# A change to a kernel

A Trainium2 kernel in raw Bass. Each change is traced through the code before it is run; then its result is given, and at the end why.

## The inputs

From the reference program:

~~~python
kernel_name = 'mk_recurrent_d2_jaxref_r4_be57a7'
~~~

The reference program's inputs, by name, type and shape:

~~~text
L0_attn_x: float32 [2, 2048, 256]
L0_attn_Wq: float32 [256, 256]
L0_attn_Wk: float32 [256, 256]
L0_attn_Wv: float32 [256, 256]
L0_attn_Wo: float32 [256, 256]
L0_ffn_router_w: float32 [256, 8]
L0_ffn_w1: float32 [8, 256, 1024]
L0_ffn_w2: float32 [8, 1024, 256]
L1_attn_W_qkv: float32 [256, 3072]
L1_attn_W_out: float32 [1024, 256]
L1_ffn_Wr: float32 [8, 256]
L1_ffn_We: float32 [8, 256, 256]
~~~

## The kernel

This version passes the check below. Parts that the changes do not touch are left out, as marked.

~~~python
from contextlib import ExitStack
import concourse.bass as bass
from concourse import mybir
F32 = mybir.dt.float32
BF16 = mybir.dt.bfloat16
F32R = mybir.dt.float32r
U32 = mybir.dt.uint32
I32 = mybir.dt.int32
ALU = mybir.AluOpType
ACT = mybir.ActivationFunctionType
X = mybir.AxisListType.X
P = 128
B, S, D = 2, 2048, 256
T = B * S
NT = T // P
CH = 512
TC = CH // P
# ... lines 18 to 22 left out
NEG = -1e30
HD = D // H
# ... lines 25 to 28 left out
GH = 4
HG = H // GH
KT = S // P
QC = S // CH
QR = 3 * HD
MR = QR + 2
HALF = P // 2
PARTS = ((0, 0), (0, 1), (1, 0))
DH = 64
J = H * DH
CAP1 = int(S * 2 / E * 1.5) + 1
def wait(eng, sem, value):
    if isinstance(value, int) and value <= 0:
        return
    eng.wait_ge(sem, value)
# ... lines 44 to 49 left out
class Chain:
    def __init__(self, eng, sem):
        self.eng, self.sem, self.base, self.k = eng, sem, 0, 0
    def link(self, ins):
        self.k += 1
        ins.then_inc(self.sem, 1)
        self.eng.wait_ge(self.sem, self.base + self.k)
class Stage:
    def __init__(self, nc, ctx, prefix=""):
        self.nc, self.ctx, self.prefix = nc, ctx, prefix
    def sb(self, name, shape, dt=F32):
        return self.ctx.enter_context(self.nc.sbuf_tensor(self.prefix + name, shape, dt))
    def ps(self, name, shape, dt=F32):
        return self.ctx.enter_context(self.nc.psum_tensor(self.prefix + name, shape, dt))
    def sem(self, name):
        return self.ctx.enter_context(self.nc.semaphore(self.prefix + name))
def build_constants(nc, keep):
    with ExitStack() as ctx:
        st = Stage(nc, ctx, "c_")
# ... lines 69 to 71 left out
        def _(pool):
            ch = Chain(pool, pool_step)
            ch.link(pool.memset(keep["identity"][:, :], 0.0))
            ch.link(pool.affine_select(out=keep["identity"][:, :], in_=keep["identity"][:, :], compare_op=ALU.not_equal,
                                       fill=1.0, base=0, pattern=[[-1, P]], channel_multiplier=1))
            ch.link(pool.tensor_copy(keep["identity16"][:, :], keep["identity"][:, :]))
            ch.link(pool.memset(keep["ones16"][:, :], 1.0))
            ch.link(pool.affine_select(out=keep["before16"][:, :], in_=keep["ones16"][:, :], compare_op=ALU.is_gt,
                                       fill=0.0, base=0, pattern=[[1, P]], channel_multiplier=-1))
            ch.link(pool.memset(keep["zero16"][:, :], 0.0))
            ch.link(pool.iota(keep["expert"][:, :, :], pattern=[[1, E], [0, NT]], base=0, channel_multiplier=0,
                              allow_small_or_imprecise_dtypes=True))
            ch.link(pool.iota(keep["expert8"][:, :, :], pattern=[[1, E], [0, NT]], base=E, channel_multiplier=0,
                              allow_small_or_imprecise_dtypes=True))
            for half, low_base in ((0, -HALF), (1, 0)):
                for part, base in ((slice(0, P), low_base), (slice(0, HALF), HALF * half)):
                    ch.link(pool.memset(keep["turn_halves"][part, half, :], 0.0))
                    ch.link(pool.affine_select(out=keep["turn_halves"][part, half, :], in_=keep["turn_halves"][part, half, :],
                                               compare_op=ALU.not_equal, fill=1.0, base=base, pattern=[[-1, P]],
                                               channel_multiplier=1))
# ... lines 92 to 100 stand in the diff
                v = keep[name][:, :, :].rearrange("p e (b t) -> p (e b) t", t=span)
                ch.link(pool.memset(v[:, :, 0:1], 0.0))
def first_max(vec, ch, keep, logits, out_max, equal, first, onehot):
    ch.link(vec.tensor_reduce(out_max, logits.rearrange("p e t -> p t e"), X, ALU.max))
    ch.link(vec.tensor_tensor(equal, logits, out_max.unsqueeze(1).to_broadcast([P, E, NT]), ALU.is_equal))
    ch.link(vec.scalar_tensor_tensor(out=equal, in0=equal, scalar=-float(E), in1=keep["expert8"][:, :, :],
                                     op0=ALU.mult, op1=ALU.add))
    ch.link(vec.tensor_reduce(first, equal.rearrange("p e t -> p t e"), X, ALU.min))
    ch.link(vec.tensor_tensor(onehot, keep["expert"][:, :, :], first.unsqueeze(1).to_broadcast([P, E, NT]), ALU.is_equal))
def places(vec, ch, keep, running, tile_before, tile_total, total, scanned, place):
    flat = "p e t -> p (e t)"
    ch.link(vec.tensor_copy(total, tile_total.rearrange("p (e t) -> p e t", e=E)))
    ch.link(vec.tensor_tensor_scan(scanned.rearrange(flat), keep[running][:, :, :].rearrange(flat), total.rearrange(flat),
                                   0.0, ALU.mult, ALU.add))
    ch.link(vec.tensor_tensor(scanned, scanned, total, ALU.subtract))
    ch.link(vec.tensor_tensor(place, scanned, tile_before.rearrange("p (e t) -> p e t", e=E), ALU.add))
# ... lines 117 to 131 left out
def inverse_root(vec, ch, out, value, half):
    ch.link(vec.tensor_scalar(value, value, EPS, None, ALU.add))
    ch.link(vec.tensor_scalar(half.bitcast(I32), value.bitcast(I32), 1, None, ALU.logical_shift_right))
    ch.link(vec.tensor_scalar(out.bitcast(I32), half.bitcast(I32), -1.0, float(0x5F3759DF), ALU.mult, ALU.add))
    for _ in range(3):
        ch.link(vec.scalar_tensor_tensor(out=half, in0=out, scalar=-0.5, in1=out, op0=ALU.mult, op1=ALU.mult))
        ch.link(vec.tensor_tensor(half, half, value, ALU.mult))
        ch.link(vec.scalar_tensor_tensor(out=out, in0=half, scalar=1.5, in1=out, op0=ALU.add, op1=ALU.mult))
ROOT_STEPS = 12
NORM_STEPS = ROOT_STEPS + 3
def layer_norm(vec, ch, src, dst, stats, mv, var, half, rstd, spare, before_write):
    for t in range(TC):
        ins = vec.bn_stats(stats[:, t, :], src[:, t, :])
    ch.link(ins)
    vec.memset(spare, 0.0)
    for t in range(TC):
        ins = vec.bn_aggr(mv[:, t, :], stats[:, t, :])
    ch.link(ins)
    ch.link(vec.tensor_copy(var, mv[:, :, 1]))
    inverse_root(vec, ch, rstd, var, half)
    before_write()
    for t in range(TC):
        ins = vec.tensor_scalar(dst[:, t, :], src[:, t, :], mv[:, t, 0:1], rstd[:, t:t + 1], ALU.subtract, ALU.mult)
    return ins
def stage_project(nc, io, keep, dram):
    with ExitStack() as ctx:
        st = Stage(nc, ctx, "p_")
# ... lines 159 to 166 left out
        half = st.sb("half", [P, 2, TC])
# ... lines 168 to 172 left out
        spare = st.sb("spare", [P, 1])
# ... lines 174 to 210 left out
        def _(sp):
# ... lines 212 to 220 left out
            def load_again(c, u):
                at = snap(sp, c * CH)
# ... lines 223 to 225 left out
            def store(c, u):
                at = snap(sp, c * CH)
# ... lines 228 to 248 left out
        def _(vec):
            vec.memset(keep["zero"][:, :], 0.0)
            ch = Chain(vec, dve_step)
            def split_weights():
                vec.wait_ge(weights_landed, 64)
                for n, (hi, lo, src) in enumerate(((wqk_r[0][:, :, :, :], wqk_r[1][:, :, :, :], wqk[:, :, :, :]),
# ... lines 255 to 257 left out
                    low_part(vec, lo, src, hi).then_inc(weights_split, 1)
            def normalise(c, n, u):
# ... lines 260 to 264 left out
                layer_norm(vec, ch, xin[:, u, :, :], xn[:, u, :, :], stats[:, u, :, :], mv[:, u, :, :], var[:, u, :],
                           half[:, u, :], rstd[:, u, :], spare[:, :], before_write).then_inc(xn_ready, 1)
# ... lines 267 to 308 left out
        def _(act):
# ... lines 310 to 333 left out
            act.activation(expd[:, :, :], shifted[:, :, :], ACT.Exp).then_inc(exp_ready, 1)
# ... lines 335 to 367 left out
def attention_steps():
    maxima, ends = [], []
    for c in range(QC):
        for g in range(GH // 2):
# ... lines 372 to 379 left out
    whole = sum(cost(u) for u in maxima)
    lead, at = 0, 0
    while at < LEAD * whole:
        at += cost(maxima[lead])
        lead += 1
    def flow(lo, hi, dg):
        for n in range(lo, hi):
            yield ("A", dg, *maxima[n])
            if n + 1 in ends:
                c = ends.index(n + 1)
                yield ("M", dg, c)
                yield ("MT", dg, c)
    def weave(ahead):
        pairs = [(c, j) for c in range(QC) for j in range(TC * (c + 1))]
        total = sum(width(*p) for p in pairs) * GH // 2
        ahead, steps, done, ahead_done, late = list(ahead), [], 0, 0, []
        def advance():
            nonlocal ahead_done
            while ahead and ahead_done * total < done * whole:
                u = ahead.pop(0)
                if u[0] == "A":
                    ahead_done += cost(u[2:])
                if u[0] == "MT":
                    late.append([u, 3])
                else:
                    steps.append(u)
        for n, (c, j) in enumerate(pairs):
            for g in range(GH // 2):
                steps.append(("S", c, j, g))
# ... lines 409 to 412 left out
                while late and late[0][1] <= 0:
                    steps.append(late.pop(0)[0])
            if n:
                pc, pj = pairs[n - 1]
                steps.append(("PV", pc, pj))
                if pj == TC * (pc + 1) - 1:
                    steps.append(("COPY", pc))
                    late.append([("O", pc), 3])
        c, j = pairs[-1]
        steps += ahead + [u for u, _ in late] + [("PV", c, j), ("COPY", c), ("O", c)]
        return steps
# ... lines 424 to 437 stand in the diff
    n_loads = q_loads * QC + k_loads
    M = GH * TC
    M_LANDED = 4 * 16
    with ExitStack() as ctx:
        st = Stage(nc, ctx, "a_")
        qa = [st.sb(f"qa{u}", [P, QC, GH // 2, CH], F32R) for u in range(2)]
        kb = [st.sb(f"kb{u}", [P, GH // 2, S], F32R) for u in range(2)]
        vg = [st.sb(f"vg{u}", [P, KT, GH, 32]) for u in range(2)]
        probs = st.sb("probs", [P, 4, 2, CH])
        best = st.sb("best", [P, QC, 2, M // 2, QC])
        neg = st.sb("neg", [P, M])
# ... lines 449 to 458 stand in the diff
        v_loaded = [st.sem(f"v_loaded{u}") for u in range(2)]
# ... lines 460 to 465 stand in the diff
        o_stored = [st.sem(f"o_stored{c}") for c in range(2)]
        dve_step = st.sem("dve_step")
        cleared, scattered = st.sem("cleared"), st.sem("scattered")
        block = ctx.enter_context(nc.Block())
        def bank_of(u, r):
            assert 2 * n_ring % RING == 0
            return ring[(r_head + u * n_ring + r) % RING]
        def half(e, rows):
            return slice(HALF * e, HALF * e + rows)
        primed = 1
        def groups(eng):
            with eng.Fori(0, HG - 1) as i:
                for u in range(2):
                    yield 2 * i + u, i, u, steps
            for u in range(2):
                yield 2 * (HG - 1) + u, HG - 1, u, (steps, last_steps)[u]
        def load_q(eng, first, u, signals):
            for c in range(QC):
                for r, part in enumerate(parts_q):
                    rows = dram["qk_parts"][0, part, bass.ds(first, GH * HD), u * S + c * CH:u * S + (c + 1) * CH]
                    for e in range(2):
                        at = HALF * e + r * HD
                        eng.dma_start(qa[u][at:at + HD, c, :, :].bitcast(F32), rows.rearrange("(g e d) n -> e d g n", e=2, d=HD)[e]
                                      ).then_inc(signals[c], 16)
        def load_k(eng, first, u, signal):
            for r, part in enumerate(parts_k):
                rows = dram["qk_parts"][1, part, bass.ds(first, GH * HD), u * S:(u + 1) * S]
                for e in range(2):
                    at = HALF * e + r * HD
                    eng.dma_start(kb[u][at:at + HD, :, :].bitcast(F32), rows.rearrange("(g e d) n -> e d g n", e=2, d=HD)[e]
                                  ).then_inc(signal, 16)
# ... lines 497 to 502 stand in the diff
            table = dram["expert_in"].rearrange("(p a) d -> p (a d)", p=P)
            n = table.shape[1] // CH
            for k in range(n):
                pool.dma_start(table[:, k * CH:(k + 1) * CH], keep["zero"][:, :]).then_inc(cleared, 16)
            pool.wait_ge(cleared, 16 * n)
            for t in range(NT):
# ... lines 509 to 514 stand in the diff
            def load(first, u):
                load_q(sp, first, u, [loaded[u]] * QC)
                load_k(sp, first, u, loaded[u])
                load_v(first, u)
            def load_v(first, u):
                for h in range(GH):
                    sp.dma_start(vg[u][:, :, h, 0:HD],
                                 dram["v"][u * S:(u + 1) * S, bass.ds(first + h * HD, HD)]
                                 .rearrange("(j p) d -> p j d", p=P)).then_inc(v_loaded[u], 16)
            def store_rows(u, c, r):
                sp.wait_ge(ring_taken, r + 1)
                for part in range(2):
                    for e in range(2):
                        at, n = HALF * e + QR + part, part * M + e * M // 2
                        sp.dma_start(qa[u][at:at + 1, c, :, :].bitcast(F32).rearrange("o g (i q) -> o (g i) q", q=P),
                                     neg_rows[n:n + M // 2, c % 2, :].bitcast(F32)).then_inc(m_landed[c], 16)
            load_q(sp, 0, 0, first_q)
            for u in range(2):
                for e in range(2):
                    at = HALF * e + QR
# ... lines 535 to 591 stand in the diff
                next_seen = False
                for s in order:
                    if s[0] == "A":
# ... lines 595 to 602 stand in the diff
                        r += 1
# ... lines 604 to 636 stand in the diff
                    elif s[0] == "O":
                        c = s[1]
# ... lines 639 to 645 stand in the diff
        @block.scalar
        def _(act):
            def store(g, i, u, c, r):
                act.wait_ge(ring_taken, r_head + g * n_ring + r + 1)
                act.dma_start(dram["attn0"][u * S + c * CH:u * S + (c + 1) * CH, bass.ds(i * GH * HD, GH * HD)]
                              .rearrange("(t p) d -> p t d", p=P),
                              oout[:, c % 2, :, :, :].rearrange("p t h d -> p t (h d)")).then_inc(o_stored[c % 2], 16)
            load_k(act, 0, 0, first_k)
            act.nop().then_inc(exp_done, primed)
            act.nop().then_inc(sums_copied, primed)
            for c in range(2):
                act.nop().then_inc(o_stored[c], 16 * primed)
            for g, i, u, order in groups(act):
# ... lines 659 to 665 stand in the diff
                        turned_at, r_turn = (idx, s[1], r), r + 1
# ... lines 667 to 698 stand in the diff
                                          negate=True))
                ch.link(vec.tensor_copy(neg_parts[:, 0, :], neg[:, :]))
                vec.tensor_tensor(neg_parts[:, 1, :], neg[:, :], neg_parts[:, 0, :].bitcast(F32), ALU.subtract
                                  ).then_inc(m_split, 1)
# ... lines 703 to 728 stand in the diff
                        _, dg, c = s
                        take_rows(c, at, bank, M_LANDED * (g + dg + (c >= 2)))
# ... lines 731 to 743 stand in the diff
    with ExitStack() as ctx:
        st = Stage(nc, ctx, "e_")
        w1 = [st.sb(f"w1_{u}", [P, KD, F]) for u in range(2)]
        w2 = [st.sb(f"w2_{u}", [P, FT, D]) for u in range(2)]
        w1_r = [[st.sb(f"w1_r{u}_{r}", [P, KD, F], F32R) for r in range(2)] for u in range(2)]
        w2_r = [[st.sb(f"w2_r{u}_{r}", [P, FT, D], F32R) for r in range(2)] for u in range(2)]
# ... lines 750 to 754 left out
        pst = [st.ps(f"pst{k}", [P, CAP0]) for k in range(KD)]
        psh = [st.ps(f"psh{k}", [P, CAP0]) for k in range(4)]
        psy = [st.ps(f"psy{k}", [P, D]) for k in range(2)]
# ... lines 758 to 894 left out
def stage_join(nc, io, keep, dram):
    with ExitStack() as ctx:
        st = Stage(nc, ctx, "j_")
# ... lines 898 to 910 left out
        half = st.sb("half", [P, 2, TC])
        rstd = st.sb("rstd", [P, 2, TC])
        spare = st.sb("spare", [P, 1])
# ... lines 914 to 920 left out
        pss = [st.ps(f"pss{k}", [P, 2, D]) for k in range(2)]
# ... lines 922 to 926 left out
        for k in range(KD):
            for n in range(3):
                at = slice(n * J, (n + 1) * J)
# ... lines 930 to 940 left out
        o_turned, ot_ready, s_ready, silu_ready = (st.sem("o_turned"), st.sem("ot_ready"), st.sem("s_ready"),
# ... lines 942 to 1009 left out
        def _(pe):
# ... lines 1011 to 1019 left out
            def front(c, n, u):
# ... lines 1021 to 1035 left out
                ins.then_inc(s_ready, 1)
# ... lines 1037 to 1052 left out
        def _(act):
# ... lines 1054 to 1059 left out
            def front(c, n, u):
                act.wait_ge(o_turned, c + 1)
                wait(act, s_ready, ago(c))
# ... lines 1063 to 1087 left out
            act.activation(small["ratio"][:, :], small["gap"][:, :], ACT.Exp).then_inc(ratio_ready, 1)
        @block.vector
        def _(vec):
            ch = Chain(vec, dve_step)
            def front(c, n, u):
                ch.base, ch.k = NORM_STEPS * c, 0
                vec.wait_ge(s_ready, c + 1)
# ... lines 1095 to 1102 left out
                vec.tensor_tensor(x1[:, u, :, :], xin[:, u, :, :], silu[:, u, :, :], ALU.add).then_inc(x1_ready, 1)
                vec.wait_ge(x1_ready, c + 1)
                layer_norm(vec, ch, x1[:, u, :, :], xn[:, u, :, :], stats[:, u, :, :], mv[:, u, :, :], var[:, u, :],
                           half[:, u, :], rstd[:, u, :], spare[:, :], lambda: wait(vec, x_turned, ago(c))
# ... lines 1107 to 1113 left out
            ch.link(vec.scalar_tensor_tensor(out=b["masked"], in0=b["onehot0"], scalar=-3.0e38, in1=L, op0=ALU.mult, op1=ALU.add))
# ... lines 1115 to 1130 left out
def window_steps():
# ... lines 1132 to 1134 left out
    steps = []
# ... lines 1136 to 1165 left out
    def within(self, order, n, who=None):
# ... lines 1167 to 1170 left out
def stage_windows(nc, io, keep, dram, out):
    steps = window_steps()
# ... lines 1173 to 1176 left out
    with ExitStack() as ctx:
        st = Stage(nc, ctx, "w_")
# ... lines 1179 to 1195 left out
        probs = st.sb("probs", [P, 4, 2, 2 * P])
# ... lines 1197 to 1202 left out
        pss = [st.ps(f"pss{k}", [P, 2, 2 * P]) for k in range(2)]
# ... lines 1204 to 1211 left out
        work_ready, s_ready, t_ready = st.sem("work_ready"), st.sem("s_ready"), st.sem("t_ready")
# ... lines 1213 to 1216 left out
        pv_done, ot_ready, y_ready, out_ready = st.sem("pv_done"), st.sem("ot_ready"), st.sem("y_ready"), st.sem("out_ready")
# ... lines 1218 to 1233 left out
        def rotary(eng, r, n, table):
# ... lines 1235 to 1239 left out
            half = slice((n % 2) * J // 2, (n % 2 + 1) * J // 2)
# ... lines 1241 to 1246 left out
        def _(sp):
# ... lines 1248 to 1250 left out
            def load_rope(at, u):
                sp.dma_start(rope[:, u, :, :], io["rope"][bass.ds(at, P), :, :]).then_inc(rope_landed[u], 16)
# ... lines 1253 to 1255 left out
            for t, u, i, order in tiles(sp):
                at = snap(sp, t * P)
# ... lines 1258 to 1265 left out
                sp.dma_start(out_rows[bass.ds(at, P), :], res[:, u, :]).then_inc(stored[u], 16)
# ... lines 1267 to 1269 left out
        def _(pool):
# ... lines 1271 to 1288 left out
            ch.link(pool.affine_select(out=own_mask[:, :], in_=own_mask[:, :], compare_op=ALU.is_ge, fill=NEG, base=0,
                                       pattern=[[-1, P]], channel_multiplier=1))
            for mask in (before_mask[:, :].unsqueeze(1), even_masks[:, :, :]):
                ch.link(pool.memset(mask, 0.0))
                ch.link(pool.affine_select(out=mask, in_=mask, compare_op=ALU.is_ge, fill=NEG, base=0,
                                           pattern=[[0, mask.shape[1]], [1, P]], channel_multiplier=-1))
# ... lines 1295 to 1302 left out
            for t, u, i, order in tiles(pool):
                ch.base, ch.k = start + t * 5, 0
                for s in order:
                    if s[0] == "N":
                        p = s[1]
                        wait(pool, inv_ready, PAIRS * t + p + 1)
                        pool.tensor_tensor(probs[:, p % 4, :, :], probs[:, p % 4, :, :],
                                           inv[:, :, p:p + 1].to_broadcast([P, 2, 2 * P]), ALU.mult).then_inc(p_ready, 1)
# ... lines 1311 to 1315 left out
        def _(pe):
            def bank_free(use, taken, order, t, n):
# ... lines 1318 to 1320 left out
                else:
                    before = [s for s in order if s[0] in use.kinds][n - 2]
                    who = emptier(before)
                    wait(pe, taken[who], use.emptied(who, t) + use.within(order, n - 1, who))
# ... lines 1325 to 1330 left out
            def project(n, bank, src):
                widths(bank, src, lambda r, k: wqkv[r][:, k, n * CH:(n + 1) * CH]).then_inc(work_ready, 1)
# ... lines 1333 to 1347 left out
            for t, u, i, order in tiles(pe):
                w = r = 0
                for s in order:
                    if s[0] == "S":
# ... lines 1352 to 1356 left out
                        mask = (even_masks[:, bass.ds(i, 1), :], before_mask[:, :].unsqueeze(1))[u]
# ... lines 1358 to 1363 left out
                        ins.then_inc(s_ready, 1)
# ... lines 1365 to 1388 left out
                    elif s[0] == "PV":
# ... lines 1390 to 1392 left out
                        wait(pe, turn_taken[who], turns.emptied(who, t) + turns.within(order, n + 1, who))
# ... lines 1394 to 1403 left out
                        ins.then_inc(pv_done, 1)
# ... lines 1405 to 1412 left out
        def _(act):
# ... lines 1414 to 1418 left out
            def high_turned(n, t, filled, bank, into):
                wait(act, t_ready, filled)
                wait(act, s_ready, PAIRS * (t + 1))
# ... lines 1422 to 1424 left out
                else:
                    for e in range(2):
                        head = slice(e * DH, (e + 1) * DH)
# ... lines 1428 to 1440 left out
            for t, u, i, order in tiles(act):
# ... lines 1442 to 1444 left out
                for s in order:
                    if s[0] == "S":
# ... lines 1447 to 1450 left out
                        wait(act, t_ready, turns.filled(t) + (turns.index(order, ("T", p - 4)) + 1 if p >= 4 else 0))
# ... lines 1452 to 1455 left out
                        if p == 1:
                            wait(act, pv_done, PAIRS * t)
# ... lines 1458 to 1464 left out
                    elif s[0] in ("T", "R"):
                        if s[0] == "T" and emptier(s) == "act":
                            wait(act, t_ready, turns.filled(t) + r + 1)
                            wait(act, pv_done, PAIRS * t + max(s[1] - 1, 0))
# ... lines 1469 to 1475 left out
                    elif s[0] == "PV" and s[1] % 4 == 3:
                        half = s[1] // 4
                        wait(act, pv_done, PAIRS * t + s[1] + 1)
                        if half == 0:
                            wait(act, y_ready, t)
                        act.copy(ot[:, 4 * half:4 * half + 4, :], pso[:, :, :]).then_inc(ot_ready, 1)
                    elif s[0] == "G":
                        act.wait_ge(work_taken["dve"], work.emptied("dve", t + 1))
                        wait(act, out_ready, t)
                        act.activation(sig[:, :], y[:, :], ACT.Exp, scale=-1.0).then_inc(sig_ready, 1)
        @block.vector
        def _(vec):
# ... lines 1488 to 1491 left out
                        ins = vec.tensor_copy(kd[u][r][:, two:two + 2, :, :], keep["zero"][:, :])
# ... lines 1493 to 1505 left out
            def low_turned(n, t, count, bank, into):
# ... lines 1507 to 1510 left out
                else:
                    for e in range(2):
                        head = slice(e * DH, (e + 1) * DH)
# ... lines 1514 to 1522 left out
            for t, u, i, order in tiles(vec):
                ch.base, ch.k = start + t * per_tile, 0
                w = r = 0
                for s in order:
                    if s[0] == "S":
                        p = s[1]
                        vec.wait_ge(s_ready, PAIRS * t + p + 1)
                        vec.tensor_reduce(top[:, :, p], pss[p % 2][:, :, :], X, ALU.max, negate=True).then_inc(top_ready, 1)
# ... lines 1531 to 1540 left out
                    elif s[0] == "E":
# ... lines 1542 to 1545 left out
                        for e in range(2):
                            weight = keep["coef"][:, bass.ds(t, 1), 2 * n + e:2 * n + e + 1].rearrange("p t e -> p (t e)")
                            part = psw[w % 2][:, e * D:(e + 1) * D]
# ... lines 1549 to 1558 left out
                    elif s[0] in ("T", "R"):
                        if s[0] == "T" and emptier(s) == "dve":
                            wait(vec, t_ready, turns.filled(t) + r + 1)
                            wait(vec, pv_done, PAIRS * t + max(s[1] - 1, 0))
                            vec.tensor_copy(pt[:, s[1] % 2, :, :], pst[r % 2][:, :, :]).then_inc(turn_taken["dve"], 1)
                        elif s[0] == "R":
                            low_turned(s[1], t, 4 * (t + 1) + s[1] + 1, r % 2, 1 - u)
                        r += 1
                    elif s[0] == "G":
                        vec.wait_ge(sig_ready, t + 1)
                        ch.link(vec.tensor_scalar(sig[:, :], sig[:, :], 1.0, None, ALU.add))
                        ch.link(vec.reciprocal(sig[:, :], sig[:, :]))
                        ch.link(vec.tensor_tensor(sig[:, :], sig[:, :], y[:, :], ALU.mult))
                    elif s[0] == "OUT":
                        wait(vec, y_ready, t + 1)
                        wait(vec, stored[u], 16 * i)
                        ins = vec.tensor_tensor(res[:, u, :], psy[:, :], sig[:, :], ALU.mult)
# ... lines 1576 to 1578 left out
                        vec.tensor_tensor(res[:, u, :], res[:, u, :], x1[:, u, :], ALU.add).then_inc(out_ready, 1)
def make_program(nc, io, out, upto=7):
# ... lines 1581 to 1589 left out
    with ExitStack() as ctx:
        st = Stage(nc, ctx)
        keep = {
# ... lines 1593 to 1595 left out
            "zero16": st.sb("zero16", [P, P], BF16),
# ... lines 1597 to 1599 left out
            "running0": st.sb("running0", [P, E, NT]),
            "running1": st.sb("running1", [P, E, NT]),
            "gate": st.sb("gate", [P, NT]),
            "slot_get": st.sb("slot_get", [P, NT], U32),
            "slot_put": st.sb("slot_put", [P, NT], U32),
            "zero": st.sb("zero", [P, CH]),
            "coef": st.sb("coef", [P, NT, E]),
# ... lines 1607 to 1613 stand in the diff
            build_constants(nc, keep)
            stage_project(nc, io, keep, dram)
            if upto >= 3:
                stage_attention(nc, io, keep, dram)
        if upto >= 4:
            stage_experts(nc, io, keep, dram)
# ... lines 1620 to 1627 left out
def declare(nc, inputs):
# ... lines 1629 to 1643 left out
    out = nc.dram_tensor("out_0", [B, S, D], F32, kind="ExternalOutput").ap()
    return named, io, out
def tables():
    import numpy as np
    inv_freq = (1.0 / np.power(np.float32(10000.0), np.arange(0, DH, 2, dtype=np.float32) / np.float32(DH))).astype(np.float32)
    angles = (np.arange(T) % S)[:, None] * inv_freq.astype(np.float64)[None, :]
# ... lines 1650 to 1659 left out
~~~

## The check

Each version is built for the chip and then run in the instruction-level simulator with its race detector on. The run must end, and the outputs must be finite and agree with the reference within bounds. A version can fail by a data race, a semaphore race, a deadlock, NaN or inf, wrong values, a read of memory that it has not written, or a refusal by the build. The simulator fills memory that was never written with NaN and refuses most reads of bytes that still belong to an earlier tile. The race detector takes semaphore waits and drains, with what follows from them, as order. Queue order serves between TensorE's matmuls and transposes, except in the row-tile case below; on another engine it does not order a compute instruction's write after an earlier compute instruction's read, whatever the distance. It also counts as data races, when nothing orders them, two engines on one PSUM bank and 32-partition quadrant, reads included; two matmuls from different row tiles of one tiling mode into one bank and quadrant; and two Pool instructions in which different Q7 cores both read or both write the same 16 partitions, the cores being counted from each operand's start partition. A wait on an engine's compute instruction covers its earlier compute instructions. Most reads of SBUF or PSUM bytes last written under another tensor's name are refused, padding included.

## Change 1, to the kernel above

~~~diff
--- before.py
+++ after.py
@@ -92,9 +92,6 @@
                     ch.link(pool.affine_select(out=keep["qk_halves"][part, half, :], in_=keep["zero16"][part, :],
                                                compare_op=ALU.is_ge, fill=NEG, base=base, pattern=[[-1, P]],
                                                channel_multiplier=1))
-                    ch.link(pool.affine_select(out=keep["kq_halves"][part, half, :], in_=keep["zero16"][part, :],
-                                               compare_op=ALU.is_ge, fill=NEG, base=-base, pattern=[[1, P]],
-                                               channel_multiplier=-1))
             ch.link(pool.memset(keep["ones32"][:, :], 1.0))
             for name, span in (("running0", NT), ("running1", NT // B)):
                 ch.link(pool.memset(keep[name][:, :, :], 1.0))
@@ -424,14 +421,15 @@
     head = list(flow(0, lead, 0))
     stream = list(flow(lead, len(maxima), 0)) + list(flow(0, lead, 1))
     return head, weave(stream), weave(flow(lead, len(maxima), 0))
-RING = 2
+RING = 3
 LEAD = 0.5
 def stage_attention(nc, io, keep, dram):
     head, steps, last_steps = attention_steps()
-    in_ring = ("A", "MT", "O")
-    r_head, n_ring = (sum(u[0] in in_ring for u in order) for order in (head, steps))
+    in_ring = {"A": 2, "MT": 1, "O": 1}
+    r_head, n_ring = (sum(in_ring.get(u[0], 0) for u in order) for order in (head, steps))
+    n_diagonal = QC * TC * GH // 2
     m_head = sum(u[0] == "M" for u in head)
-    n_s = sum(u[0] == "S" for u in steps) * 2
+    n_s = sum(u[0] == "S" for u in steps)
     n_pv = sum(u[0] == "PV" for u in steps)
     parts_q, parts_k = (0, 0, 1), (0, 1, 0)
     q_loads, k_loads = 2 * len(parts_q), 2 * len(parts_k)
@@ -449,10 +447,11 @@
         neg_parts = st.sb("neg_parts", [P, P // M, M], F32R)
         neg_rows = st.sb("neg_rows", [2 * M, 2, P], F32R)
         sums = st.sb("sums", [P, CH])
+        past = st.sb("past", [P, P])
         inv = st.sb("inv", [P, TC, GH])
         oout = st.sb("oout", [P, 2, TC, GH, HD])
-        ring = [st.ps(f"ring{k}", [P, 2, CH]) for k in range(RING)]
-        pss = [st.ps(f"pss{k}", [P, CH]) for k in range(3)]
+        ring = [st.ps(f"ring{k}", [P, CH]) for k in range(RING)]
+        pss = [st.ps(f"pss{k}", [P, 2, CH]) for k in range(2)]
         acc = st.ps("acc", [P, CH])
         loaded = [st.sem(f"loaded{u}") for u in range(2)]
         first_k, first_q = st.sem("first_k"), [st.sem(f"first_q{c}") for c in range(QC)]
@@ -460,6 +459,7 @@
         set_up, ones_set = st.sem("set_up"), st.sem("ones_set")
         ring_full, ring_taken = st.sem("ring_full"), st.sem("ring_taken")
         s_ready, exp_done, pv_done = st.sem("s_ready"), st.sem("exp_done"), st.sem("pv_done")
+        future_cleared = st.sem("future_cleared")
         sums_copied = st.sem("sums_copied")
         m_split = st.sem("m_split")
         m_landed = [st.sem(f"m_landed{c}") for c in range(QC)]
@@ -497,6 +497,9 @@
         @block.gpsimd
         def _(pool):
             ch = Chain(pool, set_up)
+            ch.link(pool.memset(past[:, :], 1.0))
+            ch.link(pool.affine_select(out=past[:, :], in_=past[:, :], compare_op=ALU.is_ge, fill=0.0, base=0,
+                                       pattern=[[1, P]], channel_multiplier=-1))
             for u in range(2):
                 ch.link(pool.memset(vg[u][:, :, :, :], 0.0))
                 ch.link(pool.memset(vg[u][:, :, :, HD:HD + 1], 1.0))
@@ -509,6 +512,19 @@
                 pool.indirect_dma_start(dram["expert_in"], bass.IndirectOffsetOnAxis(ap=keep["slot_put"][:, t:t + 1], axis=0),
                                         keep["xn_all"][:, t, :], None, bounds_check=E * CAP0 - 1, oob_is_err=False
                                         ).then_inc(scattered, 16)
+            for g, i, u, order in groups(pool):
+                idx = 0
+                for s in order:
+                    if s[0] == "S":
+                        _, c, j, hp = s
+                        if j >= TC * c:
+                            lo = (j - TC * c) * P
+                            pool.wait_ge(exp_done, primed + g * n_s + idx + 1)
+                            block_probs = probs[:, idx % GH, :, lo:lo + P]
+                            pool.scalar_tensor_tensor(out=block_probs, in0=block_probs, scalar=3.0e38,
+                                                      in1=past[:, :].unsqueeze(1).to_broadcast([P, 2, P]),
+                                                      op0=ALU.min, op1=ALU.mult).then_inc(future_cleared, 1)
+                        idx += 1
             pool.wait_ge(scattered, 16 * NT)
         @block.sync
         def _(sp):
@@ -535,57 +551,65 @@
                     sp.dma_start(kb[u][at:at + 2, :, :].bitcast(F32).rearrange("o g (k n) -> o (g k) n", n=CH),
                                  keep["ones32"][0:2, :].unsqueeze(1).to_broadcast([2, GH // 2 * S // CH, CH])
                                  ).then_inc(ones_set, 16)
-            sp.wait_ge(set_up, 4)
+            sp.wait_ge(set_up, 6)
             load_v(0, 0)
-            for r, s in enumerate(s for s in head if s[0] in in_ring):
+            r = 0
+            for s in head:
                 if s[0] == "MT":
                     store_rows(0, s[2], r)
+                r += in_ring.get(s[0], 0)
             for g, i, u, order in groups(sp):
                 if not (isinstance(g, int) and g == 2 * HG - 1):
                     first = snap(sp, (i + u) * GH * HD)
                     sp.wait_ge(pv_done, primed + g * n_pv)
                     load(first, 1 - u)
-                for r, s in enumerate(s for s in order if s[0] in in_ring):
+                r = 0
+                for s in order:
                     if s[0] == "MT":
                         store_rows((u + s[1]) % 2, s[2], r_head + g * n_ring + r)
+                    r += in_ring.get(s[0], 0)
             for c in range(2):
                 sp.wait_ge(o_stored[c], 16 * (primed + QC * HG))
         @block.tensor
         def _(pe):
-            def masked(bank, e, x, mask, stop):
-                return pe.matmul(bank, keep["turn_halves"][half(e, HALF), x, :], keep[mask][half(e, HALF), x, :],
+            def masked(bank, e, x, stop):
+                return pe.matmul(bank, keep["turn_halves"][half(e, HALF), x, :], keep["qk_halves"][half(e, HALF), x, :],
                                  start=False, stop=stop)
-            def a_step(u, s, r, bank):
+            def a_step(u, s, r, banks):
                 _, dg, g, i, k = s
                 keys = min(CH, (i + 1) * P - k * CH)
                 diagonal = k == i // TC
-                wait(pe, ring_taken, r + 1 - RING)
+                wait(pe, ring_taken, r + 2 - RING)
                 for e in range(2):
-                    ins = pe.matmul(bank[:, e, 0:keys], qa[u][half(e, QR), i // TC, g, (i % TC) * P:(i % TC + 1) * P],
+                    ins = pe.matmul(banks[e][:, 0:keys], qa[u][half(e, QR), i // TC, g, (i % TC) * P:(i % TC + 1) * P],
                                     kb[u][half(e, QR), g, k * CH:k * CH + keys], start=True, stop=not diagonal)
+                    if not diagonal:
+                        ins.then_inc(ring_full, 1)
                 if diagonal:
                     for x in range(2):
                         for e in range(2):
-                            ins = masked(bank[:, e, keys - P:keys], e, x, "qk_halves", x == 1)
-                ins.then_inc(ring_full, 1)
+                            ins = masked(banks[e][:, keys - P:keys], e, x, x == 1)
+                            if x == 1:
+                                ins.then_inc(ring_full, 1)
             def m_turn(n, r, bank):
                 pe.wait_ge(m_split, n + 1)
                 wait(pe, ring_taken, r + 1 - RING)
-                pe.transpose(bank[:, 0, 0:P], neg_parts[:, :, :].bitcast(F32).rearrange("p r n -> p (r n)"),
+                pe.transpose(bank[:, 0:P], neg_parts[:, :, :].bitcast(F32).rearrange("p r n -> p (r n)"),
                              keep["identity"][:, :]).then_inc(ring_full, 1)
             pe.nop().then_inc(pv_done, primed)
             pe.wait_ge(first_k, 16 * k_loads)
-            m, chunk = 0, -1
-            for r, s in enumerate(s for s in head if s[0] in in_ring):
+            m, chunk, r = 0, -1, 0
+            for s in head:
                 if s[0] == "A":
                     if s[3] // TC != chunk:
                         chunk = s[3] // TC
                         pe.wait_ge(first_q[chunk], 16 * q_loads)
-                    a_step(0, s, r, ring[r % RING])
+                    a_step(0, s, r, [ring[(r + e) % RING] for e in range(2)])
                 if s[0] == "MT":
                     m_turn(m, r, ring[r % RING])
                     m += 1
-            pe.wait_ge(set_up, 4)
+                r += in_ring.get(s[0], 0)
+            pe.wait_ge(set_up, 6)
             pe.wait_ge(ones_set, 64)
             for g, i, u, order in groups(pe):
                 idx = pv = m = r = 0
@@ -595,8 +619,8 @@
                         if s[1] == 1 and not next_seen:
                             next_seen = True
                             pe.wait_ge(loaded[1 - u], 16 * n_loads * (i + 1))
-                        a_step((u + s[1]) % 2, s, r_head + g * n_ring + r, bank_of(u, r))
-                        r += 1
+                        a_step((u + s[1]) % 2, s, r_head + g * n_ring + r, [bank_of(u, r + e) for e in range(2)])
+                        r += 2
                     elif s[0] == "MT":
                         m_turn(m_head + g * QC + m, r_head + g * n_ring + r, bank_of(u, r))
                         m += 1
@@ -604,33 +628,28 @@
                     elif s[0] == "S":
                         _, c, j, hp = s
                         lo = max(0, j - TC * c) * P
-                        diagonal = j >= TC * c
                         if j == 0 and hp == 0:
                             pe.wait_ge(m_landed[c], M_LANDED * (g + 1))
                         pe.wait_ge(exp_done, primed + g * n_s + max(idx - 1, 0))
                         for e in range(2):
-                            ins = pe.matmul(pss[(idx + e) % 3][:, lo:CH], kb[u][half(e, MR), hp, j * P:(j + 1) * P],
-                                            qa[u][half(e, MR), c, hp, lo:CH], start=True, stop=not diagonal)
-                            if not diagonal:
-                                ins.then_inc(s_ready, 1)
-                        if diagonal:
-                            for x in range(2):
-                                for e in range(2):
-                                    ins = masked(pss[(idx + e) % 3][:, lo:lo + P], e, x, "kq_halves", x == 1)
-                                    if x == 1:
-                                        ins.then_inc(s_ready, 1)
-                        idx += 2
+                            ins = pe.matmul(pss[idx % 2][:, e, lo:CH], kb[u][half(e, MR), hp, j * P:(j + 1) * P],
+                                            qa[u][half(e, MR), c, hp, lo:CH], start=True, stop=True)
+                        ins.then_inc(s_ready, 1)
+                        idx += 1
                     elif s[0] == "PV":
                         _, c, j = s
                         lo = max(0, j - TC * c) * P
-                        pe.wait_ge(exp_done, primed + g * n_s + GH * (pv + 1))
+                        if j < TC * c:
+                            pe.wait_ge(exp_done, primed + g * n_s + GH // 2 * (pv + 1))
+                        else:
+                            pe.wait_ge(future_cleared, g * n_diagonal + GH // 2 * (j + 1))
                         if c == 0 and j == 0:
                             pe.wait_ge(v_loaded[u], 16 * GH * (i + 1))
                         if j == 0:
                             pe.wait_ge(sums_copied, primed + g * QC + c)
                         for h in range(GH):
                             ins = pe.matmul(acc[32 * h:32 * h + 32, lo:CH], vg[u][:, j, h, :],
-                                            probs[:, 2 * (pv % 2) + h // 2, h % 2, lo:CH],
+                                            probs[:, GH // 2 * (pv % 2) + h // 2, h % 2, lo:CH],
                                             start=(j == 0), stop=(j == TC * (c + 1) - 1))
                         ins.then_inc(pv_done, 1)
                         pv += 1
@@ -639,7 +658,7 @@
                         pe.wait_ge(sums_copied, primed + g * QC + c + 1)
                         pe.wait_ge(ring_taken, r_head + g * n_ring + r + 1 - RING)
                         for t in range(TC):
-                            ins = pe.transpose(bank_of(u, r)[:, 0, t * P:(t + 1) * P], sums[:, t * P:(t + 1) * P],
+                            ins = pe.transpose(bank_of(u, r)[:, t * P:(t + 1) * P], sums[:, t * P:(t + 1) * P],
                                                keep["identity"][:, :])
                         ins.then_inc(ring_full, 1)
                         r += 1
@@ -659,7 +678,7 @@
                 idx = r = pv = r_turn = 0
                 turned_at = None
                 for s in order:
-                    if turned_at and idx >= turned_at[0] + 6:
+                    if turned_at and idx >= turned_at[0] + 3:
                         store(g, i, u, *turned_at[1:])
                         turned_at = None
                     if s[0] == "O":
@@ -667,32 +686,32 @@
                     if s[0] == "S":
                         _, c, j, hp = s
                         lo = max(0, j - TC * c) * P
-                        act.wait_ge(pv_done, primed + g * n_pv + max(idx // GH - 1, 0))
-                        for e in range(2):
-                            act.wait_ge(s_ready, g * n_s + idx + 1)
-                            act.activation(probs[:, (idx // 2) % 4, e, lo:CH], pss[idx % 3][:, lo:CH], ACT.Exp
-                                           ).then_inc(exp_done, 1)
-                            idx += 1
+                        act.wait_ge(pv_done, primed + g * n_pv + max(idx // (GH // 2) - 1, 0))
+                        act.wait_ge(s_ready, g * n_s + idx + 1)
+                        act.activation(probs[:, idx % GH, :, lo:CH], pss[idx % 2][:, :, lo:CH], ACT.Exp
+                                       ).then_inc(exp_done, 1)
+                        idx += 1
                     elif s[0] == "PV":
                         pv += 1
                     elif s[0] == "COPY":
                         act.wait_ge(pv_done, primed + g * n_pv + pv)
                         act.wait_ge(ring_full, r_head + g * n_ring + r_turn)
                         act.copy(sums[:, :], acc[:, :]).then_inc(sums_copied, 1)
-                    elif s[0] in in_ring:
-                        r += 1
+                    if s[0] in in_ring:
+                        r += in_ring[s[0]]
                 store(g, i, u, *turned_at[1:])
         @block.vector
         def _(vec):
             ch = Chain(vec, dve_step)
             per_group = 2 * QC + QC
             ch_head = 2 * m_head + 1
-            def take(s, r, bank):
+            def take(s, r, banks):
                 _, _, g, i, k = s
                 keys = min(CH, (i + 1) * P - k * CH)
-                vec.wait_ge(ring_full, r + 1)
-                vec.tensor_reduce(best[:, i // TC, :, g * TC + i % TC, k], bank[:, :, 0:keys], X, ALU.max
-                                  ).then_inc(ring_taken, 1)
+                for e in range(2):
+                    vec.wait_ge(ring_full, r + e + 1)
+                    vec.tensor_reduce(best[:, i // TC, e, g * TC + i % TC, k:k + 1], banks[e][:, 0:keys], X, ALU.max
+                                      ).then_inc(ring_taken, 1)
             def split(c, r):
                 vec.wait_ge(ring_taken, r)
                 ch.link(vec.tensor_reduce(neg[:, :], best[:, c, :, :, 0:c + 1].rearrange("p e n k -> p (e n) k"), X, ALU.max,
@@ -703,26 +722,26 @@
             def take_rows(c, r, bank, landed):
                 vec.wait_ge(ring_full, r + 1)
                 wait(vec, m_landed[(c - 2) % QC], landed)
-                vec.tensor_copy(neg_rows[:, c % 2, :], bank[0:2 * M, 0, 0:P]).then_inc(ring_taken, 1)
+                vec.tensor_copy(neg_rows[:, c % 2, :], bank[0:2 * M, 0:P]).then_inc(ring_taken, 1)
             for rest in range(2, P // M):
                 ins = vec.tensor_copy(neg_parts[:, rest, :], keep["zero"][:, 0:M])
             ch.link(ins)
             r = 0
             for s in head:
                 if s[0] == "A":
-                    take(s, r, ring[r % RING])
+                    take(s, r, [ring[(r + e) % RING] for e in range(2)])
                 elif s[0] == "M":
                     split(s[2], r)
                 elif s[0] == "MT":
                     take_rows(s[2], r, ring[r % RING], 0)
-                r += s[0] in in_ring
+                r += in_ring.get(s[0], 0)
             for g, i, u, order in groups(vec):
                 ch.base, ch.k = ch_head + g * per_group, 0
                 r = 0
                 for s in order:
                     at, bank = r_head + g * n_ring + r, bank_of(u, r)
                     if s[0] == "A":
-                        take(s, at, bank)
+                        take(s, at, [bank_of(u, r + e) for e in range(2)])
                     elif s[0] == "M":
                         split(s[2], at)
                     elif s[0] == "MT":
@@ -731,13 +750,13 @@
                     elif s[0] == "O":
                         c = s[1]
                         vec.wait_ge(ring_full, at + 1)
-                        t4 = bank[:, 0, :].rearrange("p (t h x) -> p t h x", t=TC, h=GH)
+                        t4 = bank[:, :].rearrange("p (t h x) -> p t h x", t=TC, h=GH)
                         ch.link(vec.reciprocal(inv[:, :, :], t4[:, :, :, HD:HD + 1].rearrange("p t h x -> p t (h x)")))
                         vec.wait_ge(o_stored[c % 2], 16 * (primed + 2 * g + c // 2))
                         vec.tensor_tensor(oout[:, c % 2, :, :, :], t4[:, :, :, 0:HD],
                                           inv[:, :, :].unsqueeze(3).to_broadcast([P, TC, GH, HD]), ALU.mult
                                           ).then_inc(ring_taken, 1)
-                    r += s[0] in in_ring
+                    r += in_ring.get(s[0], 0)
 def stage_experts(nc, io, keep, dram):
     ST = CAP0 // P
     PIECES = 2 * KD
@@ -1607,7 +1626,7 @@
         }
         with ExitStack() as front:
             early = Stage(nc, front)
-            for name in ("turn_halves", "qk_halves", "kq_halves"):
+            for name in ("turn_halves", "qk_halves"):
                 keep[name] = early.sb(name, [P, 2, P], BF16)
             keep["ones32"] = early.sb("ones32", [P, CH])
             keep["xn_all"] = early.sb("xn_all", [P, NT, D])
~~~

### Trace

1. Hunks in order.
 - Constants: `kq_halves` construction is dropped.
 - `RING` goes 2 to 3; `in_ring` becomes weights A 2, MT 1, O 1; `n_diagonal` is added; `n_s` is halved.
 - Buffers: `past` is new; `ring` is 3 tensors of [P, CH]; `pss` is 2 tensors of [P, 2, CH].
 - Semaphore `future_cleared` is new.
 - Pool: builds `past`, then loops over groups, clearing diagonal blocks of `probs`.
 - SP and PE: `set_up` waits go 4 to 6; `r` is counted by weight.
 - PE: `a_step` writes two ring slots; S loses its mask and signals once; PV on a diagonal waits on `future_cleared`.
 - ACT: one Exp per S over both `e`.
 - DVE: `take` becomes two reductions; `take_rows` and O index 2-D banks.
 - `keep` loses `kq_halves`.

2. Space. PSUM: 3 ring banks, 2 x 4 KiB of `pss` (4 banks) and `acc` (1) make 8 banks, as many as before (4+3+1). Each `[:, e, :]` is 512 fp32, one 2 KiB bank, so no matmul crosses a bank. SBUF: `past` adds 128 x 4 = 512 B; `kq_halves` frees 2 x 128 x 2 = 512 B.

3. Does `assert 2 * n_ring % RING == 0` hold with 3? The printed weave emits the whole list of maxima once in every group but the last (lead.. and then 0..lead). The loop body is left out; `keys = min(CH, (i + 1) * P - k * CH)` and `diagonal = k == i // TC` imply k = 0..c, so A count = 2*4*(1+2+3+4) = 80. With 4 MT and 4 O, `n_ring` = 160+8 = 168, divisible by 3. Then `(r_head + u * n_ring + r) % RING` agrees with the running index in every group.

4. Ring reuse. For A at r, the slots are r and r+1; the later one last held r-2, so `ring_taken` must reach r-1. The wait is `r + 2 - RING` = r-1. At r=0 it is skipped; at r=2 it asks for 1, freeing ring[0] for e=1. MT and O wait r-2, covering r-3. DVE increments once per slot, in order, and the PE increments `ring_full` once per bank: off-diagonal after each matmul, on-diagonal after x==1 for e=0, then e=1. `take` waits r+e+1, matching.

5. Could two row tiles meet in one bank? `half(e, ...)` puts e=0 at partition 0 and e=1 at 64. A writes e=0 and e=1 in different ring tensors. When ring[0] changes from row tile 0 to 1, the `ring_taken` wait lies between, and DVE's reduction had waited for the earlier matmul. In `pss`, e selects its own bank always. DVE reading bank e=0 while the PE fills e=1 concerns different banks.

6. S signals only on the e=1 matmul. Is e=0 covered? The Trainium skill's TensorE page states that matmuls start and complete in program order even across row tiles, making a single increment on the last one sound. Covered.

7. `pss` reuse: S at idx writes slot idx%2, last read by Exp idx-2. Required `exp_done` is primed + g*80 + idx-1; the wait is `max(idx - 1, 0)`. n_s = 40 pairs x 2 = 80. At idx=0 in a later group it demands all earlier Exps; at idx=79 it demands 78 in the group. Exp waits `g * n_s + idx + 1`. It reads `lo:CH` of both halves, exactly what was written, spanning two banks, which the skill's advanced page allows in one instruction.

8. `probs` reuse. Exp idx writes slot idx%4, last used by PV idx//2-2; the wait `idx // (GH // 2) - 1` covers it. idx=4 asks for 1 PV; idx=0..3 ask for every PV of earlier groups. PV reads `2 * (pv % 2) + h // 2, h % 2`; S hp=h//2 wrote slot (2pv+hp)%4, same.

9. Pool clearing. It waits `primed + g * n_s + idx + 1`, so the Exp has landed. Diagonal pairs run j=0..15 across c, two increments each: `n_diagonal` = 4*4*4//2 = 32. PV (c, j) waits g*32 + 2(j+1): first 2, j=7 is 16, last 32. Both hp blocks are therefore clear, and through Pool's wait both Exps are ordered. The next Exp into that slot waits for `pv_done`, hence after Pool. Different Pool instructions start at partition 0, so cores do not mix partitions.

10. Mask value: `past[p, q]` keeps 1 where q-p >= 0, with p a key and q a query: causal. Unmasked columns beyond the block (q > lo+P) are all past. The row maximum still uses `qk_halves`. Can the exponent of a future score give inf, then NaN? `op0=ALU.min` with 3.0e38 precedes the multiply by 0, so 0 results. An intermediate inf needs a future score over 88 above the causal maximum; the printed lines give no magnitude, but normalised inputs make that unlikely. The sums column gets zeros, so normalisation holds.

11. Legality of `pool.scalar_tensor_tensor`: fp32 SBUF operands, a zero-step broadcast, no PSUM. The Trainium skill does not say whether Pool takes this exact opcode; Pool runs a broadcast `tensor_tensor` on an equal pattern elsewhere. Some doubt remains.

12. `set_up`: memset and affine_select of `past`, then four `vg` memsets, total 6. Both waits now ask 6. Pool itself waits after every link, so `past` is complete before use.

13. WAR on `inv` with the deeper ring: in `last_steps` the ahead work ends midway, so O(2) and O(3) may be adjacent slots, and O(3)'s `ring_taken` wait does not cover O(2). Does anything else? ACT's `store` for O(2) waits `ring_taken` for it, three S after O, before COPY(3); COPY feeds `sums_copied`, then the PE's transpose, then DVE's `ring_full`. Between groups the final `store` does likewise. The change `idx >= turned_at[0] + 3` is the former six half-steps. Ordered.

14. ACT's `r`: O records `r` before `r += in_ring[s[0]]`, now a separate `if`, which still runs once for O. SP uses r before adding. Both match the PE.

15. Deadlock: Pool depends only on its DMAs and Exps whose S the PE issues before the PV that waits. DVE's O waits on a store two O's back, which ACT issues before the intervening COPY. An A needs only slots up to r-2, all already issued. No cycle.

16. Weighing: counts, banks and masks all close. The riskiest new access is Pool's in-place write of `probs`, closed by `pe.wait_ge(future_cleared, g * n_diagonal + GH // 2 * (j + 1))`. Residual risks are opcode acceptance and an intermediate inf. The forecast is a pass.

Verdict before the run: it passes the check (chance of passing: 86 in 100).

### Result

The version was refused by the build.

~~~text
ValueError: I-1627: Engine Pool is invalid for TensorScalarPtr instruction. Must be DVE. A scalar_tensor_tensor runs only on the Vector engine (DVE), and the compiler refuses the program. Use nc.vector.scalar_tensor_tensor
  line 1676, in kernel: make_program(nc, io, out)
  line 1636, in make_program: stage_attention(nc, io, keep, dram)
  line 497, in stage_attention: @block.gpsimd
  line 524, in _: pool.scalar_tensor_tensor(out=block_probs, in0=block_probs, scalar=3.0e38,
~~~

## Trying a fix

Step 11 found this fault as a doubt: I-1627 refuses Engine Pool for the `pool.scalar_tensor_tensor` on `block_probs`, line 524. Pool must clear the block with an instruction it accepts; `pool.affine_select` already serves in place with pattern `[[0, n], [1, P]]` in `stage_windows`.

~~~diff
--- before.py
+++ after.py
@@ -522,7 +522,6 @@
                             pool.wait_ge(exp_done, primed + g * n_s + idx + 1)
                             block_probs = probs[:, idx % GH, :, lo:lo + P]
-                            pool.scalar_tensor_tensor(out=block_probs, in0=block_probs, scalar=3.0e38,
-                                                      in1=past[:, :].unsqueeze(1).to_broadcast([P, 2, P]),
-                                                      op0=ALU.min, op1=ALU.mult).then_inc(future_cleared, 1)
+                            pool.affine_select(out=block_probs, in_=block_probs, compare_op=ALU.is_ge, fill=0.0, base=0,
+                                               pattern=[[0, 2], [1, P]], channel_multiplier=-1).then_inc(future_cleared, 1)
                         idx += 1
             pool.wait_ge(scattered, 16 * NT)
~~~

The select keeps a probability where q - p >= 0 and writes 0 elsewhere, for both `e`, so it needs neither the clamp nor the multiply. `past` stays built but unread, which leaves `set_up` at 6 and the space totals alone. Waits and `future_cleared` counts are unchanged. The remaining risk is a fault that the refusal hid, in the ring order around `inv` or in the left-out lines; a pass is likely. Chance of passing: 86 in 100.

The patched version passed the check.

The run confirms that Pool accepts the `affine_select` and that no second fault showed; the patched version was not run on a chip. The patch cures the fault for the check, with the waits and `future_cleared` counts kept. It gives up the clamp and multiply, and leaves `past`, its two links and 512 B per partition unread. Moving the `scalar_tensor_tensor` to `vec`, with its wait and increment, would also meet the engine rule, but it would need its own check against the order of the Vector engine's other waits, and it was not run.

## Why change 1 failed

The deciding rule comes from the message: the instruction behind `scalar_tensor_tensor` belongs to the Vector engine alone. The refusal falls while `stage_attention` is being traced, before any semaphore or value matters. Before the change this could not arise, because the future keys were masked by the PE through `kq_halves`, and every printed `scalar_tensor_tensor` was called on `vec`.

On a chip. The build refuses this version, so no program exists and nothing reaches a chip.

The trace in hindsight. Step 11 reached the right line and left it open, then leaned on Pool running "a broadcast `tensor_tensor` on an equal pattern elsewhere". That is another instruction and shows nothing about this one. Step 16 then reduced "opcode acceptance" to a residual risk and forecast a pass, which was wrong. The printed code gave a strong sign, though not the rule: `first_max` and `inverse_root` call `scalar_tensor_tensor` on `vec`, while the printed Pool compute instructions are `memset`, `affine_select`, `iota`, `tensor_copy` and `tensor_tensor`. The call was new to its engine.

Step 7's "Required `exp_done` is primed + g*80 + idx-1" agrees with `max(idx - 1, 0)`. Step 10 rightly raised an intermediate inf; the patched version needs no `ALU.min` clamp, since its `affine_select` fills future positions with 0.0 by position instead of multiplying, so inf times 0 cannot arise there. Step 12's total of 6 holds for the failing version and for the patched version, which still builds `past`.

To carry over. When a change issues an instruction on an engine that runs it nowhere else in the kernel, settle whether that engine accepts that exact instruction; for `scalar_tensor_tensor` the build accepts only the Vector engine, and Pool's use of `tensor_tensor` is no evidence.
